# A change to a kernel

A Trainium2 kernel in Tile. Each change is traced through the code before it is run; then its result is given, and at the end why.

## The inputs

The reference program's inputs, by name, type and shape:

~~~text
L0_attn_hidden_states: float32 [8, 256, 256]
L0_attn_Wq: float32 [2048, 256]
L0_attn_Wk: float32 [2048, 256]
L0_attn_Wv: float32 [2048, 256]
L0_attn_Wg: float32 [2048, 256]
L0_attn_Wo: float32 [256, 2048]
L0_attn_Ws1: float32 [16, 256]
L0_attn_Ws2: float32 [1024, 16]
L0_attn_bs2: float32 [1024]
L0_attn_g_norm_weight: float32 [128]
L0_ffn_gate_W_packed: int32 [2048, 128]
L0_ffn_gate_scales: float32 [2048, 8]
L0_ffn_up_W_packed: int32 [2048, 128]
L0_ffn_up_scales: float32 [2048, 8]
L0_ffn_down_W_packed: int32 [256, 1024]
L0_ffn_down_scales: float32 [256, 64]
~~~

## The kernel

This version passes the check below.

~~~python
from collections import deque
from contextlib import ExitStack
import numpy as np
import concourse.bass as bass
import concourse.tile as tile
from concourse import mybir
from concourse._compat import with_exitstack
from concourse.masks import make_identity, make_upper_triangular
F32 = mybir.dt.float32
I32 = mybir.dt.int32
AF = mybir.ActivationFunctionType
ALU = mybir.AluOpType
AX = mybir.AxisListType
PSUM = bass.MemoryType.PSUM
P = 128
B, T, D = 8, 256, 256
H, DK, M = 16, 128, 64
MLP = 2048
NQ = MLP // 32 // 8
NTOK = B * T
G = 512
NG = NTOK // G
TC = G // P
EPS = 1e-5
CLAMP = 32.0
SCALE = DK ** -0.5
GELU_C = 0.7978845608028654
GELU_A = 0.044715
@with_exitstack
def layer_kernel(ctx: ExitStack, tc: tile.TileContext, a: dict, out: bass.AP):
    nc = tc.nc
    const = ctx.enter_context(tc.tile_pool(name="const", bufs=1))
    ps_p = ctx.enter_context(tc.tile_pool(name="ps", bufs=8, space=PSUM))
    ln = ctx.enter_context(tc.tile_pool(name="ln", bufs=1))
    ff = ctx.enter_context(tc.tile_pool(name="ff", bufs=2))
    aw = ctx.enter_context(tc.tile_pool(name="aw", bufs=2))
    p1 = ctx.enter_context(tc.tile_pool(name="p1", bufs=1))
    p2 = ctx.enter_context(tc.tile_pool(name="p2", bufs=2))
    def bank():
        return ps_p.tile([P, 512], F32, tag="ps", name="ps")
    res = const.tile([P, NTOK // P, D], F32, tag="res", name="res")
    xT = const.tile([P, 2, NTOK], F32, tag="xT", name="xT")
    ident = const.tile([P, P], F32, tag="ident", name="ident")
    mask = const.tile([P, 3 * P], F32, tag="mask", name="mask")
    tri, ones = mask[:, 0:P], mask[:, P : 2 * P]
    nhalf = const.tile([P, TC], F32, tag="nhalf", name="nhalf")
    bm2 = const.tile([P, 1], F32, tag="bm2", name="bm2")
    bm6 = const.tile([P, 1], F32, tag="bm6", name="bm6")
    cos = const.tile([P, T], F32, tag="cos", name="cos")
    sin = const.tile([P, T], F32, tag="sin", name="sin")
    w_s1 = const.tile([P, 2, 16], F32, tag="w_s1", name="w_s1")
    w_s2 = const.tile([17, H * M], F32, tag="w_s2", name="w_s2")
    gw = const.tile([P, 1], F32, tag="gw", name="gw")
    w_o = const.tile([P, H, D], F32, tag="w_o", name="w_o")
    w_gate = const.tile([P, 2, MLP], F32, tag="w_gate", name="w_gate")
    w_up = const.tile([P, 2, MLP], F32, tag="w_up", name="w_up")
    w_down = const.tile([P, 2, MLP], F32, tag="w_down", name="w_down")
    w_dn = w_down.rearrange("p n (c d) -> p (n c) d", d=D)
    steps = [(g, hp) for g in range(NG) for hp in range(H // 2)]
    wts = {}
    def load_x(g):
        nc.sync.dma_start(
            out=res[:, g * TC : (g + 1) * TC, :],
            in_=a["x"][g * G : (g + 1) * G, :].rearrange("(i p) d -> p i d", p=P),
        )
    def load_w(n):
        w = aw.tile([P, 4, 2, 2 * DK], F32, tag="wts", name="wts")
        for k in range(0, 4, 2):
            nc.sync.dma_start(out=w[:, k : k + 2], in_=a["wqkvg"][steps[n][1]][:, k : k + 2])
        wts[n] = w
    load_x(0)
    nc.sync.dma_start(out=w_s1.rearrange("p c f -> p (c f)"), in_=a["ws1"])
    nc.sync.dma_start(out=w_s2[0:16, :], in_=a["ws2"])
    nc.sync.dma_start(out=w_s2[16:17, :], in_=a["bs2"])
    load_w(0)
    nc.sync.dma_start(out=cos, in_=a["cos"])
    nc.sync.dma_start(out=sin, in_=a["sin"])
    load_w(1)
    make_identity(nc, ident)
    nc.gpsimd.memset(ones, 1.0)
    make_upper_triangular(nc, mask[:, 0:P])
    make_upper_triangular(nc, mask[:, 2 * P : 3 * P])
    nc.gpsimd.memset(nhalf, -0.5)
    nc.gpsimd.memset(bm2, -2.0)
    nc.gpsimd.memset(bm6, -6.0)
    ctx.enter_context(tc.manual_schedule())
    def norm(g):
        st = ln.tile([P, TC, 6], F32, tag="st", name="st")
        mv = ln.tile([P, TC, 2], F32, tag="mv", name="mv")
        rstd = ln.tile([P, TC], F32, tag="rstd", name="rstd")
        for i in range(TC):
            nc.vector.bn_stats(st[:, i, :], res[:, g * TC + i, :])
            nc.vector.bn_aggr(mv[:, i, :], st[:, i, :])
        nc.vector.tensor_scalar(rstd, mv[:, :, 1], EPS, None, ALU.add)
        nc.gpsimd.tensor_tensor(rstd, rstd, nhalf, ALU.pow)
        for h in (0, 2):
            xn = ln.tile([P, 2, D], F32, tag="xn", name="xn")
            for i in range(2):
                nc.vector.tensor_scalar(
                    xn[:, i, :], res[:, g * TC + h + i, :], mv[:, h + i, 0:1],
                    rstd[:, h + i : h + i + 1], ALU.subtract, ALU.mult,
                )
            yield
            ps = bank()
            for c in range(2):
                for i in range(2):
                    nc.tensor.transpose(
                        ps[:, (2 * c + i) * P : (2 * c + i + 1) * P], xn[:, i, c::2], ident
                    )
            t = g * G + h * P
            nc.scalar.copy(xT[:, :, t : t + 2 * P], ps.rearrange("p (c t) -> p c t", c=2))
    LD, CH = 512, 256
    def decode():
        for name, w in (("gate", w_gate), ("up", w_up), ("down", w_down)):
            for l in range(0, MLP, LD):
                pks = ff.tile([P, LD], I32, tag="f", name="pk", bufs=8)
                scs = ff.tile([P, LD], F32, tag="f", name="sc", bufs=8)
                nc.sync.dma_start(out=pks, in_=a[name][:, l : l + LD])
                for r in range(8):
                    nc.sync.dma_start(
                        out=scs[16 * r : 16 * r + 16, :],
                        in_=a[name + "_s"][r : r + 1, l : l + LD].to_broadcast([16, LD]),
                    )
                for o in range(0, LD, CH):
                    part(pks[:, o : o + CH], scs[:, o : o + CH], w[:, :, l + o : l + o + CH])
                    yield
    def part(pk, sc, w):
        u = ff.tile([P, 2, CH], I32, tag="f", name="u", bufs=8)
        sg = ff.tile([P, 2, CH], I32, tag="f", name="sg", bufs=8)
        nc.vector.tensor_scalar(u[:, 0, :], pk, 7, None, ALU.bitwise_and)
        nc.vector.tensor_scalar(u[:, 1, :], pk, 4, 7, ALU.logical_shift_right, ALU.bitwise_and)
        nc.vector.tensor_scalar(sg[:, 0, :], pk, 8, 28, ALU.bitwise_and, ALU.logical_shift_left)
        nc.vector.tensor_scalar(sg[:, 1, :], pk, 128, 24, ALU.bitwise_and, ALU.logical_shift_left)
        ra = ff.tile([P, 2, CH], F32, tag="f", name="ra", bufs=8)
        rb = ff.tile([P, 2, CH], F32, tag="f", name="rb", bufs=8)
        nc.scalar.activation(ra, u, AF.Relu, bias=bm2, scale=0.5)
        nc.scalar.activation(rb, u, AF.Relu, bias=bm6)
        nc.gpsimd.tensor_tensor(ra, ra, rb, ALU.add)
        nc.vector.scalar_tensor_tensor(rb, u, 0.5, ra, ALU.mult, ALU.add)
        nc.gpsimd.tensor_tensor(rb, rb, sc.unsqueeze(1).to_broadcast([P, 2, CH]), ALU.mult)
        nc.vector.tensor_tensor(w.bitcast(I32), rb.bitcast(I32), sg, ALU.bitwise_xor)
    inter = {}
    left = [MLP // P // 4 + H // 2 // 2] * NG
    def added(g, i):
        done[g, i] = done.get((g, i), 0) + 1
        if done[g, i] == left[g]:
            t = g * TC + i
            nc.sync.dma_start(
                out=out[t * P : (t + 2) * P, :].rearrange("(i p) d -> p i d", p=P),
                in_=res[:, t : t + 2, :],
            )
    done = {}
    def ffn_block(g, n):
        gs = slice(g * G, (g + 1) * G)
        ns = slice(n * P, (n + 1) * P)
        pg = bank()
        for c in range(2):
            nc.tensor.matmul(
                pg, lhsT=w_gate[:, c, ns], rhs=xT[:, c, gs], start=c == 0, stop=c == 1
            )
        t = ff.tile([P, G], F32, tag="f", name="t", bufs=8)
        nc.scalar.activation(t, pg, AF.Square)
        nc.gpsimd.tensor_scalar(t, t, GELU_A, 1.0, ALU.mult, ALU.add)
        nc.vector.tensor_tensor(t, pg, t, ALU.mult)
        yield
        pu = bank()
        for c in range(2):
            nc.tensor.matmul(
                pu, lhsT=w_up[:, c, ns], rhs=xT[:, c, gs], start=c == 0, stop=c == 1
            )
        nc.scalar.activation(t, t, AF.Tanh, scale=GELU_C)
        nc.vector.scalar_tensor_tensor(t, t, 1.0, pg, ALU.add, ALU.mult)
        it = ff.tile([P, G], F32, tag="f", name="inter", bufs=8)
        nc.vector.scalar_tensor_tensor(it, t, 0.5, pu, ALU.mult, ALU.mult)
        inter[g, n] = it
    def ffn_down(g, q, i):
        ps = bank().rearrange("p (i d) -> p i d", i=2)
        for k in range(2):
            for n in range(4 * q, 4 * q + 4):
                nc.tensor.matmul(
                    ps[:, k, :], lhsT=inter[g, n][:, (i + k) * P : (i + k + 1) * P],
                    rhs=w_dn[:, n, :], start=n % 4 == 0, stop=n % 4 == 3,
                )
        r = res[:, g * TC + i : g * TC + i + 2, :]
        nc.vector.tensor_tensor(r, ps, r, ALU.add)
        added(g, i)
    def ffn():
        for g in range(NG):
            for q in range(4):
                for n in range(4 * q, 4 * q + 4):
                    yield from ffn_block(g, n)
                    yield
                for i in (0, 2):
                    ffn_down(g, q, i)
                    yield
    cos_b = cos.unsqueeze(1).to_broadcast([P, 2, T])
    sin_b = sin.unsqueeze(1).to_broadcast([P, 2, T])
    rTs = {}
    def load_wo():
        nc.sync.dma_start(out=gw, in_=a["gw"])
        for h in range(0, H, 4):
            nc.sync.dma_start(out=w_o[:, h : h + 4, :], in_=a["wo"][:, h : h + 4, :])
            nc.gpsimd.tensor_scalar(
                w_o[:, h : h + 4, :], w_o[:, h : h + 4, :], gw, 0.5, ALU.mult, ALU.mult
            )
    def low_rank(g):
        rT = p1.tile([17, G], F32, tag="rT", name="rT")
        nc.gpsimd.memset(rT, 1.0)
        ps = bank()
        for c in range(2):
            nc.tensor.matmul(
                ps[0:16, :], lhsT=w_s1[:, c, :], rhs=xT[:, c, g * G : (g + 1) * G],
                start=c == 0, stop=c == 1,
            )
        nc.scalar.copy(rT[0:16, :], ps[0:16, :])
        rTs[g] = rT
    def rope(w, gs, tag):
        ps = bank()
        for c in range(2):
            nc.tensor.matmul(ps, lhsT=w[:, c, :], rhs=xT[:, c, gs], start=c == 0, stop=c == 1)
        y = p2.tile([P, 2, T], F32, tag=tag, name=tag)
        z = p2.tile([P, 2, T], F32, tag="z", name="z")
        pv = ps.rearrange("p (b t) -> p b t", b=2)
        nc.scalar.copy(z[0:64], pv[64:128])
        nc.scalar.copy(z[64:128], pv[0:64])
        nc.vector.tensor_tensor(y, pv, cos_b, ALU.mult)
        nc.gpsimd.tensor_tensor(z, z, sin_b, ALU.mult)
        nc.gpsimd.tensor_tensor(y, y, z, ALU.add)
        return y
    def project(n, to):
        g, hp = steps[n]
        gs = slice(g * G, (g + 1) * G)
        ms = slice(hp * P, (hp + 1) * P)
        w, rT = wts[n], rTs[g]
        es = to["es"] = p2.tile([P, TC, P], F32, tag="es", name="es")
        esT = to["esT"] = p2.tile([P, G], F32, tag="esT", name="esT")
        enz = to["enz"] = p2.tile([P, TC, P], F32, tag="enz", name="enz")
        ps = bank()
        for i in range(TC):
            nc.tensor.matmul(
                ps[:, i * P : (i + 1) * P], lhsT=rT[:, i * P : (i + 1) * P], rhs=w_s2[:, ms],
                start=True, stop=True,
            )
        nc.vector.tensor_scalar(
            es.rearrange("p i m -> p (i m)"), ps, CLAMP, -CLAMP, ALU.min, ALU.max
        )
        nc.scalar.activation(es, es, AF.Exp)
        yield
        to["q"], to["k"] = [], []
        for j in range(2):
            js = slice(j * DK, (j + 1) * DK)
            to["q"].append(rope(w[:, 0, :, js], gs, "q"))
            yield
            to["k"].append(rope(w[:, 1, :, js], gs, "k"))
            yield
            if j == 0:
                ps = bank().rearrange("p (i m) -> p i m", m=P)
                nc.tensor.matmul(ps[:, 0::2, :], lhsT=tri, rhs=es[:, 0::2, :], start=True, stop=True)
                nc.tensor.matmul(ps[:, 1::2, :], lhsT=ones, rhs=es[:, 0::2, :], start=True, stop=False)
                nc.tensor.matmul(ps[:, 1::2, :], lhsT=tri, rhs=es[:, 1::2, :], start=False, stop=True)
                for i in range(TC):
                    nc.vector.reciprocal(enz[:, i, :], ps[:, i, :])
                yield
        v = to["v"] = p2.tile([P, TC, 2 * DK], F32, tag="v", name="v")
        sg = to["sg"] = p2.tile([P, TC, 2 * DK], F32, tag="sgate", name="sgate")
        for which in (2, 3):
            for i in range(0, TC, 2):
                ps = bank().rearrange("p (i d) -> p i d", i=2)
                for k in range(2):
                    tt = slice(g * G + (i + k) * P, g * G + (i + k + 1) * P)
                    for c in range(2):
                        nc.tensor.matmul(
                            ps[:, k, :], lhsT=xT[:, c, tt], rhs=w[:, which, c, :],
                            start=c == 0, stop=c == 1,
                        )
                if which == 2:
                    nc.scalar.copy(v[:, i : i + 2, :], ps)
                else:
                    s = sg[:, i : i + 2, :]
                    nc.scalar.activation(s, ps, AF.Tanh, scale=0.5)
                    nc.vector.scalar_tensor_tensor(s, s, 1.0, ps, ALU.add, ALU.mult)
                yield
        ps = bank()
        nc.tensor.matmul(ps, lhsT=w_s2[:, ms], rhs=rT, start=True, stop=True)
        nc.vector.tensor_scalar(esT, ps, CLAMP, -CLAMP, ALU.min, ALU.max)
        nc.scalar.activation(esT, esT, AF.Exp)
        yield
    def attend(es, esT, enz, v, sg, q, k, ogT):
        ats = {}
        for j in range(2):
            for b in range(2):
                ps = bank()
                nc.tensor.matmul(
                    ps[:, 0:T], lhsT=k[j][:, b, 0:P], rhs=q[j][:, b, :], start=True, stop=True
                )
                nc.tensor.matmul(
                    ps[:, T : T + P], lhsT=k[j][:, b, P:T], rhs=q[j][:, b, P:T],
                    start=True, stop=True,
                )
                at = p2.tile([P, 3 * P], F32, tag="at", name="at", bufs=5)
                nc.vector.tensor_tensor(at, ps[:, 0 : 3 * P], mask, ALU.mult)
                ats[j, b] = at
        yield 0.08
        ok = bank().rearrange("p (i m) -> p i m", m=P)
        for j in range(2):
            for b in range(2):
                at, mj = ats[j, b], slice(j * M, (j + 1) * M)
                nc.tensor.matmul(
                    ok[:, 2 * b, mj], lhsT=at[:, 0:P], rhs=es[:, 2 * b, mj],
                    start=True, stop=True,
                )
                nc.tensor.matmul(
                    ok[:, 2 * b + 1, mj], lhsT=at[:, P : 2 * P], rhs=es[:, 2 * b, mj],
                    start=True, stop=False,
                )
                nc.tensor.matmul(
                    ok[:, 2 * b + 1, mj], lhsT=at[:, 2 * P : 3 * P], rhs=es[:, 2 * b + 1, mj],
                    start=False, stop=True,
                )
        pr = p1.tile([P, TC * 2, M], F32, tag="pr", name="pr")
        prf = pr.rearrange("p k m -> p (k m)")
        enzf = enz.rearrange("p i m -> p (i m)")
        mx = p2.tile([P, TC * 2], F32, tag="mx", name="mx")
        sm = p2.tile([P, TC * 2], F32, tag="smx", name="smx")
        nc.vector.tensor_tensor(prf, ok.rearrange("p i m -> p (i m)"), enzf, ALU.mult)
        nc.vector.tensor_reduce(mx, pr, AX.X, ALU.max)
        nc.gpsimd.tensor_tensor(
            pr, pr, mx.unsqueeze(2).to_broadcast([P, TC * 2, M]), ALU.subtract
        )
        nc.scalar.activation(prf, prf, AF.Exp, scale=SCALE)
        yield 0.2
        nc.vector.tensor_reduce(sm, pr, AX.X, ALU.add)
        nc.vector.reciprocal(sm, sm)
        nc.gpsimd.tensor_tensor(prf, prf, enzf, ALU.mult)
        nc.vector.tensor_tensor(
            pr, pr, sm.unsqueeze(2).to_broadcast([P, TC * 2, M]), ALU.mult
        )
        yield 0.2
        ps = bank()
        for i in range(TC):
            nc.tensor.transpose(ps[:, i * P : (i + 1) * P], prf[:, i * P : (i + 1) * P], ident)
        prT = p1.tile([P, G], F32, tag="prT", name="prT")
        nc.scalar.copy(prT, ps)
        yield 0.08
        wt = {}
        for b in range(2):
            for j in range(2):
                mj, t0 = slice(j * M, (j + 1) * M), b * T
                ps = bank()
                nc.tensor.matmul(
                    ps[:, 0:T], lhsT=esT[mj, t0 : t0 + P], rhs=prT[mj, t0 : t0 + T],
                    start=True, stop=True,
                )
                nc.tensor.matmul(
                    ps[:, T : T + P], lhsT=esT[mj, t0 + P : t0 + T], rhs=prT[mj, t0 + P : t0 + T],
                    start=True, stop=True,
                )
                wt[j, b] = p2.tile([P, 3 * P], F32, tag="at", name="wt", bufs=5)
                nc.vector.tensor_tensor(wt[j, b], ps[:, 0 : 3 * P], mask, ALU.mult)
        yield 0.08
        ogs = []
        for j in range(2):
            po = bank().rearrange("p (i d) -> p i d", d=DK)
            for b in range(2):
                w = wt[j, b]
                v0 = v[:, 2 * b, j * DK : (j + 1) * DK]
                v1 = v[:, 2 * b + 1, j * DK : (j + 1) * DK]
                nc.tensor.matmul(po[:, 2 * b, :], lhsT=w[:, 0:P], rhs=v0, start=True, stop=True)
                nc.tensor.matmul(
                    po[:, 2 * b + 1, :], lhsT=w[:, P : 2 * P], rhs=v0, start=True, stop=False
                )
                nc.tensor.matmul(
                    po[:, 2 * b + 1, :], lhsT=w[:, 2 * P : 3 * P], rhs=v1, start=False, stop=True
                )
            ss = p2.tile([P, TC], F32, tag="ss", name="ss")
            og = p2.tile([P, TC, DK], F32, tag="og", name="og")
            for i in range(TC):
                nc.scalar.activation(
                    og[:, i, :], po[:, i, :], AF.Square, accum_out=ss[:, i : i + 1]
                )
            nc.vector.tensor_scalar(ss, ss, 1.0 / DK, EPS, ALU.mult, ALU.add)
            nc.gpsimd.tensor_tensor(ss, ss, nhalf, ALU.pow)
            for i in range(TC):
                nc.vector.scalar_tensor_tensor(
                    og[:, i, :], po[:, i, :], ss[:, i : i + 1],
                    sg[:, i, j * DK : (j + 1) * DK], ALU.mult, ALU.mult,
                )
            ogs.append(og)
            yield (0.06, 0.16)[j]
        for j in range(2):
            ps = bank()
            for i in range(TC):
                nc.tensor.transpose(ps[:, i * P : (i + 1) * P], ogs[j][:, i, :], ident)
            to = p2.tile([P, G], F32, tag="ogT", name="ogT", bufs=5)
            nc.scalar.copy(to, ps)
            ogT.append(to)
            yield (0.06, 0.08)[j]
    def close(g, hp, ogT):
        for i in range(0, TC, 2):
            ps = bank().rearrange("p (i d) -> p i d", i=2)
            for k in range(2):
                for hh in range(4):
                    nc.tensor.matmul(
                        ps[:, k, :], lhsT=ogT[hh][:, (i + k) * P : (i + k + 1) * P],
                        rhs=w_o[:, (hp // 2) * 4 + hh, :], start=hh == 0, stop=hh == 3,
                    )
            r = res[:, g * TC + i : g * TC + i + 2, :]
            nc.vector.tensor_tensor(r, ps, r, ALU.add)
            added(g, i)
            yield
    N = len(steps)
    DEC, FIRST = 3, 8
    LAST = 18
    banks = NG * (MLP // P * 2 + 8)
    decoding, feeding = decode(), ffn()
    fed = 0
    for _ in norm(0):
        pass
    low_rank(0)
    ready = {}
    for _ in project(0, ready):
        pass
    load_wo()
    ogT, closing = [], iter(())
    for n, (g, hp) in enumerate(steps):
        side = []
        following = {}
        if n + 1 < N:
            g1 = steps[n + 1][0]
            if n + 2 < N:
                load_w(n + 2)
            if hp == 0 and g + 1 < NG:
                load_x(g + 1)
            if hp == 5 and g + 1 < NG:
                norms = norm(g + 1)
                side += [norms] * 3
            if hp == 7:
                low_rank(g + 1)
            side += [project(n + 1, following)] * 11
        more = 0
        if n >= FIRST:
            more = (banks - LAST) * (n + 1 - FIRST) // (N - 1 - FIRST) - fed if n < N - 1 else banks - fed
            fed += more
        extra = [closing] * 2 + [feeding] * more
        if n < FIRST:
            extra += [decoding] * DEC
        closing = iter(())
        order = sorted(
            [((i + 0.5) / len(s), k, x) for k, s in enumerate((extra, side)) if s for i, x in enumerate(s)],
            key=lambda e: e[:2],
        )
        order = deque(x for _, _, x in order)
        total, share = len(order), 0.0
        for part_of in attend(**ready, ogT=ogT):
            share += part_of
            while order and total - len(order) < share * total - 1e-6:
                next(order.popleft(), None)
        while order:
            next(order.popleft(), None)
        if hp % 2 == 1:
            closing = close(g, hp, ogT)
            ogT = []
        ready = following
    for _ in closing:
        pass
def _tables():
    pos = np.arange(T, dtype=np.float32)
    inv = np.float32(1.0) / np.float32(10000.0) ** (
        np.arange(0, DK, 2, dtype=np.float32) / np.float32(DK)
    )
    ang = (pos[None, :] * inv[:, None].astype(np.float32)).astype(np.float32)
    c, s = np.cos(ang).astype(np.float32), np.sin(ang).astype(np.float32)
    return np.concatenate([c, c]), np.concatenate([-s, s])
def _layout(x):
    c = np.ascontiguousarray
    half = MLP // 2
    def pairs(ws):
        w = np.stack([w.T.reshape(P, 2, H // 2, 2 * DK) for w in ws])
        return c(w.transpose(3, 1, 0, 2, 4))
    def packed_in(w):
        return c(w.reshape(half, 2, -1).transpose(2, 1, 0).reshape(-1, MLP))
    cos, sin = _tables()
    n = {k: np.asarray(v) for k, v in x.items()}
    at, ff = "L0_attn_", "L0_ffn_"
    return {
        "x": c(n[at + "hidden_states"].reshape(NTOK, D)),
        "wqkvg": pairs([n[at + w] for w in ("Wq", "Wk", "Wv", "Wg")]),
        "wo": c(n[at + "Wo"].T.reshape(H, DK, D).transpose(1, 0, 2)),
        "ws1": c(n[at + "Ws1"].T.reshape(P, 32)),
        "ws2": c(n[at + "Ws2"].T),
        "bs2": c(n[at + "bs2"].reshape(1, H * M)),
        "gw": c(n[at + "g_norm_weight"].reshape(DK, 1)),
        "gate": packed_in(n[ff + "gate_W_packed"]),
        "gate_s": packed_in(n[ff + "gate_scales"]),
        "up": packed_in(n[ff + "up_W_packed"]),
        "up_s": packed_in(n[ff + "up_scales"]),
        "down": c(n[ff + "down_W_packed"].T.reshape(8, P, D).transpose(1, 0, 2).reshape(P, MLP)),
        "down_s": c(n[ff + "down_scales"].T.reshape(8, NQ, D).transpose(1, 0, 2).reshape(NQ, MLP)),
        "cos": c(cos),
        "sin": c(sin),
    }
def kernel(**inputs):
    import concourse.bacc as bacc
    from concourse.bass_utils import run_bass_kernel_spmd
    nc = bacc.Bacc("TRN2", target_bir_lowering=False, num_devices=1)
    arrays, aps = {}, {}
    for name, v in _layout(inputs).items():
        key = f"in_{name}_dram"
        arrays[key] = v
        aps[name] = nc.dram_tensor(key, v.shape, mybir.dt.from_np(v.dtype), kind="ExternalInput").ap()
    out = nc.dram_tensor("out_0_dram", (NTOK, D), F32, kind="ExternalOutput").ap()
    with tile.TileContext(nc) as tc:
        layer_kernel(tc, aps, out)
    r = run_bass_kernel_spmd(nc, [arrays], core_ids=[0])
    return r.results[0]["out_0_dram"].reshape(B, T, D)
~~~

## The check

Each version is built for the chip and then run in the instruction-level simulator with its race detector on. The run must end, and the outputs must be finite and agree with the reference within bounds. A version can fail by a data race, a semaphore race, a deadlock, NaN or inf, wrong values, a read of memory that it has not written, or a refusal by the build. The simulator fills memory that was never written with NaN and refuses most reads of bytes that still belong to an earlier tile. Tile gives a tile its slot at its first write; tiles of one tag take their slots in the order in which the code first writes them, while other ready work may be reordered; a deadlock over slots is found when the kernel is built.

## Change 1, to the kernel above

~~~diff
--- before.py
+++ after.py
@@ -1,4 +1,3 @@
-from collections import deque
 from contextlib import ExitStack
 import numpy as np
 import concourse.bass as bass
@@ -48,8 +47,9 @@
     bm6 = const.tile([P, 1], F32, tag="bm6", name="bm6")
     cos = const.tile([P, T], F32, tag="cos", name="cos")
     sin = const.tile([P, T], F32, tag="sin", name="sin")
-    w_s1 = const.tile([P, 2, 16], F32, tag="w_s1", name="w_s1")
-    w_s2 = const.tile([17, H * M], F32, tag="w_s2", name="w_s2")
+    w_s1 = const.tile([P, 2, 64], F32, tag="w_s1", name="w_s1")
+    w_s2 = const.tile([64, H * M], F32, tag="w_s2", name="w_s2")
+    one_at = const.tile([64, 1], F32, tag="one_at", name="one_at")
     gw = const.tile([P, 1], F32, tag="gw", name="gw")
     w_o = const.tile([P, H, D], F32, tag="w_o", name="w_o")
     w_gate = const.tile([P, 2, MLP], F32, tag="w_gate", name="w_gate")
@@ -70,8 +70,10 @@
         wts[n] = w
     load_x(0)
     nc.sync.dma_start(out=w_s1.rearrange("p c f -> p (c f)"), in_=a["ws1"])
-    nc.sync.dma_start(out=w_s2[0:16, :], in_=a["ws2"])
-    nc.sync.dma_start(out=w_s2[16:17, :], in_=a["bs2"])
+    nc.sync.dma_start(out=one_at, in_=a["one_at"])
+    for r in (0, 32):
+        nc.sync.dma_start(out=w_s2[r : r + 16, :], in_=a["ws2"])
+        nc.sync.dma_start(out=w_s2[r + 16 : r + 17, :], in_=a["bs2"])
     load_w(0)
     nc.sync.dma_start(out=cos, in_=a["cos"])
     nc.sync.dma_start(out=sin, in_=a["sin"])
@@ -204,15 +206,14 @@
                 w_o[:, h : h + 4, :], w_o[:, h : h + 4, :], gw, 0.5, ALU.mult, ALU.mult
             )
     def low_rank(g):
-        rT = p1.tile([17, G], F32, tag="rT", name="rT")
-        nc.gpsimd.memset(rT, 1.0)
+        rT = p1.tile([64, G], F32, tag="rT", name="rT")
         ps = bank()
         for c in range(2):
             nc.tensor.matmul(
-                ps[0:16, :], lhsT=w_s1[:, c, :], rhs=xT[:, c, g * G : (g + 1) * G],
+                ps[0:64, :], lhsT=w_s1[:, c, :], rhs=xT[:, c, g * G : (g + 1) * G],
                 start=c == 0, stop=c == 1,
             )
-        nc.scalar.copy(rT[0:16, :], ps[0:16, :])
+        nc.scalar.activation(rT, ps[0:64, :], AF.Identity, bias=one_at)
         rTs[g] = rT
     def rope(w, gs, tag):
         ps = bank()
@@ -227,24 +228,24 @@
         nc.gpsimd.tensor_tensor(z, z, sin_b, ALU.mult)
         nc.gpsimd.tensor_tensor(y, y, z, ALU.add)
         return y
-    def project(n, to):
+    def project_qk(n):
         g, hp = steps[n]
         gs = slice(g * G, (g + 1) * G)
         ms = slice(hp * P, (hp + 1) * P)
-        w, rT = wts[n], rTs[g]
+        w, rT, to = wts[n], rTs[g], of[n]
         es = to["es"] = p2.tile([P, TC, P], F32, tag="es", name="es")
-        esT = to["esT"] = p2.tile([P, G], F32, tag="esT", name="esT")
+        esT = to["esT"] = p2.tile([P, G], F32, tag="esT", name="esT", bufs=3)
         enz = to["enz"] = p2.tile([P, TC, P], F32, tag="enz", name="enz")
-        ps = bank()
+        ps, psT = bank(), bank()
         for i in range(TC):
+            ts = slice(i * P, (i + 1) * P)
+            nc.tensor.matmul(ps[:, ts], lhsT=rT[0:17, ts], rhs=w_s2[0:17, ms], start=True, stop=True)
             nc.tensor.matmul(
-                ps[:, i * P : (i + 1) * P], lhsT=rT[:, i * P : (i + 1) * P], rhs=w_s2[:, ms],
-                start=True, stop=True,
+                psT[:, ts], lhsT=w_s2[32:49, ms], rhs=rT[32:49, ts], start=True, stop=True
             )
-        nc.vector.tensor_scalar(
-            es.rearrange("p i m -> p (i m)"), ps, CLAMP, -CLAMP, ALU.min, ALU.max
-        )
-        nc.scalar.activation(es, es, AF.Exp)
+        for t, q in ((es.rearrange("p i m -> p (i m)"), ps), (esT, psT)):
+            nc.vector.tensor_scalar(t, q, CLAMP, -CLAMP, ALU.min, ALU.max)
+            nc.scalar.activation(t, t, AF.Exp)
         yield
         to["q"], to["k"] = [], []
         for j in range(2):
@@ -261,6 +262,9 @@
                 for i in range(TC):
                     nc.vector.reciprocal(enz[:, i, :], ps[:, i, :])
                 yield
+    def project_vg(n):
+        g, hp = steps[n]
+        w, to = wts[n], of[n]
         v = to["v"] = p2.tile([P, TC, 2 * DK], F32, tag="v", name="v")
         sg = to["sg"] = p2.tile([P, TC, 2 * DK], F32, tag="sgate", name="sgate")
         for which in (2, 3):
@@ -280,13 +284,9 @@
                     nc.scalar.activation(s, ps, AF.Tanh, scale=0.5)
                     nc.vector.scalar_tensor_tensor(s, s, 1.0, ps, ALU.add, ALU.mult)
                 yield
-        ps = bank()
-        nc.tensor.matmul(ps, lhsT=w_s2[:, ms], rhs=rT, start=True, stop=True)
-        nc.vector.tensor_scalar(esT, ps, CLAMP, -CLAMP, ALU.min, ALU.max)
-        nc.scalar.activation(esT, esT, AF.Exp)
-        yield
-    def attend(es, esT, enz, v, sg, q, k, ogT):
-        ats = {}
+    def scores(n):
+        q, k = of[n]["q"], of[n]["k"]
+        ats = of[n]["at"] = {}
         for j in range(2):
             for b in range(2):
                 ps = bank()
@@ -300,7 +300,8 @@
                 at = p2.tile([P, 3 * P], F32, tag="at", name="at", bufs=5)
                 nc.vector.tensor_tensor(at, ps[:, 0 : 3 * P], mask, ALU.mult)
                 ats[j, b] = at
-        yield 0.08
+    def softmax(n):
+        ats, es, enz = of[n]["at"], of[n]["es"], of[n]["enz"]
         ok = bank().rearrange("p (i m) -> p i m", m=P)
         for j in range(2):
             for b in range(2):
@@ -317,7 +318,7 @@
                     ok[:, 2 * b + 1, mj], lhsT=at[:, 2 * P : 3 * P], rhs=es[:, 2 * b + 1, mj],
                     start=False, stop=True,
                 )
-        pr = p1.tile([P, TC * 2, M], F32, tag="pr", name="pr")
+        pr = of[n]["pr"] = p1.tile([P, TC * 2, M], F32, tag="pr", name="pr")
         prf = pr.rearrange("p k m -> p (k m)")
         enzf = enz.rearrange("p i m -> p (i m)")
         mx = p2.tile([P, TC * 2], F32, tag="mx", name="mx")
@@ -328,21 +329,22 @@
             pr, pr, mx.unsqueeze(2).to_broadcast([P, TC * 2, M]), ALU.subtract
         )
         nc.scalar.activation(prf, prf, AF.Exp, scale=SCALE)
-        yield 0.2
         nc.vector.tensor_reduce(sm, pr, AX.X, ALU.add)
         nc.vector.reciprocal(sm, sm)
         nc.gpsimd.tensor_tensor(prf, prf, enzf, ALU.mult)
         nc.vector.tensor_tensor(
             pr, pr, sm.unsqueeze(2).to_broadcast([P, TC * 2, M]), ALU.mult
         )
-        yield 0.2
+    def turn(n):
+        prf = of[n]["pr"].rearrange("p k m -> p (k m)")
         ps = bank()
         for i in range(TC):
             nc.tensor.transpose(ps[:, i * P : (i + 1) * P], prf[:, i * P : (i + 1) * P], ident)
-        prT = p1.tile([P, G], F32, tag="prT", name="prT")
+        prT = of[n]["prT"] = p1.tile([P, G], F32, tag="prT", name="prT")
         nc.scalar.copy(prT, ps)
-        yield 0.08
-        wt = {}
+    def weights(n):
+        prT, esT = of[n]["prT"], of[n]["esT"]
+        wt = of[n]["wt"] = {}
         for b in range(2):
             for j in range(2):
                 mj, t0 = slice(j * M, (j + 1) * M), b * T
@@ -357,8 +359,9 @@
                 )
                 wt[j, b] = p2.tile([P, 3 * P], F32, tag="at", name="wt", bufs=5)
                 nc.vector.tensor_tensor(wt[j, b], ps[:, 0 : 3 * P], mask, ALU.mult)
-        yield 0.08
-        ogs = []
+    def outputs(n):
+        wt, v, sg = of[n]["wt"], of[n]["v"], of[n]["sg"]
+        ogs = of[n]["og"] = []
         for j in range(2):
             po = bank().rearrange("p (i d) -> p i d", d=DK)
             for b in range(2):
@@ -386,16 +389,18 @@
                     sg[:, i, j * DK : (j + 1) * DK], ALU.mult, ALU.mult,
                 )
             ogs.append(og)
-            yield (0.06, 0.16)[j]
+    def turn_back(n):
+        ogT = of[n]["ogT"] = []
         for j in range(2):
             ps = bank()
             for i in range(TC):
-                nc.tensor.transpose(ps[:, i * P : (i + 1) * P], ogs[j][:, i, :], ident)
-            to = p2.tile([P, G], F32, tag="ogT", name="ogT", bufs=5)
+                nc.tensor.transpose(ps[:, i * P : (i + 1) * P], of[n]["og"][j][:, i, :], ident)
+            to = p2.tile([P, G], F32, tag="ogT", name="ogT", bufs=4)
             nc.scalar.copy(to, ps)
             ogT.append(to)
-            yield (0.06, 0.08)[j]
-    def close(g, hp, ogT):
+    def close(n):
+        g, hp = steps[n]
+        ogT = of[n - 1]["ogT"] + of[n]["ogT"]
         for i in range(0, TC, 2):
             ps = bank().rearrange("p (i d) -> p i d", i=2)
             for k in range(2):
@@ -409,58 +414,69 @@
             added(g, i)
             yield
     N = len(steps)
+    of = {n: {} for n in range(N)}
     DEC, FIRST = 3, 8
-    LAST = 18
     banks = NG * (MLP // P * 2 + 8)
+    weight = [0.0] * FIRST + [1.0] * (N - 1 - FIRST) + [1.5, 2.0]
     decoding, feeding = decode(), ffn()
     fed = 0
     for _ in norm(0):
         pass
     low_rank(0)
-    ready = {}
-    for _ in project(0, ready):
+    for _ in project_qk(0):
         pass
     load_wo()
-    ogT, closing = [], iter(())
-    for n, (g, hp) in enumerate(steps):
+    closing = iter(())
+    for n in range(N + 1):
         side = []
-        following = {}
+        if n + 2 < N:
+            load_w(n + 2)
+        if n < N:
+            g, hp = steps[n]
+            if g + 1 < NG:
+                if hp == 0:
+                    load_x(g + 1)
+                if hp == 5:
+                    side += [norm(g + 1)] * 3
+                if hp == 7:
+                    low_rank(g + 1)
         if n + 1 < N:
-            g1 = steps[n + 1][0]
-            if n + 2 < N:
-                load_w(n + 2)
-            if hp == 0 and g + 1 < NG:
-                load_x(g + 1)
-            if hp == 5 and g + 1 < NG:
-                norms = norm(g + 1)
-                side += [norms] * 3
-            if hp == 7:
-                low_rank(g + 1)
-            side += [project(n + 1, following)] * 11
-        more = 0
-        if n >= FIRST:
-            more = (banks - LAST) * (n + 1 - FIRST) // (N - 1 - FIRST) - fed if n < N - 1 else banks - fed
-            fed += more
-        extra = [closing] * 2 + [feeding] * more
-        if n < FIRST:
-            extra += [decoding] * DEC
+            side += [project_qk(n + 1)] * 6
+        if n < N:
+            side += [project_vg(n)] * 4
+        upto = round(banks * sum(weight[: n + 1]) / sum(weight))
+        extra = [closing] * 2 + [feeding] * (upto - fed) + [decoding] * (DEC * (n < FIRST))
+        fed = upto
         closing = iter(())
-        order = sorted(
-            [((i + 0.5) / len(s), k, x) for k, s in enumerate((extra, side)) if s for i, x in enumerate(s)],
-            key=lambda e: e[:2],
-        )
-        order = deque(x for _, _, x in order)
-        total, share = len(order), 0.0
-        for part_of in attend(**ready, ogT=ogT):
-            share += part_of
-            while order and total - len(order) < share * total - 1e-6:
-                next(order.popleft(), None)
-        while order:
-            next(order.popleft(), None)
-        if hp % 2 == 1:
-            closing = close(g, hp, ogT)
-            ogT = []
-        ready = following
+        mixed = [((i + 0.5) / len(x), k, x[i]) for k, x in enumerate((extra, side)) for i in range(len(x))]
+        order = [x for _, _, x in sorted(mixed, key=lambda e: e[:2])]
+        sent = 0
+        def fill(share):
+            nonlocal sent
+            upto = round(share * len(order))
+            for x in order[sent:upto]:
+                next(x, None)
+            sent = max(sent, upto)
+        if n < N:
+            scores(n)
+        fill(0.12)
+        if n:
+            turn(n - 1)
+        fill(0.2)
+        if n < N:
+            softmax(n)
+        fill(0.4)
+        if n:
+            weights(n - 1)
+        fill(0.52)
+        if n:
+            outputs(n - 1)
+        fill(0.9)
+        if n:
+            turn_back(n - 1)
+        fill(1.0)
+        if n and (n - 1) % 2 == 1:
+            closing = close(n - 1)
     for _ in closing:
         pass
 def _tables():
@@ -486,7 +502,8 @@
         "x": c(n[at + "hidden_states"].reshape(NTOK, D)),
         "wqkvg": pairs([n[at + w] for w in ("Wq", "Wk", "Wv", "Wg")]),
         "wo": c(n[at + "Wo"].T.reshape(H, DK, D).transpose(1, 0, 2)),
-        "ws1": c(n[at + "Ws1"].T.reshape(P, 32)),
+        "ws1": c(np.pad(n[at + "Ws1"].T.reshape(P, 2, 1, 16), [(0, 0)] * 3 + [(0, 16)]).repeat(2, 2).reshape(P, 128)),
+        "one_at": (np.arange(64) % 32 == 16).astype(np.float32).reshape(64, 1),
         "ws2": c(n[at + "Ws2"].T),
         "bs2": c(n[at + "bs2"].reshape(1, H * M)),
         "gw": c(n[at + "g_norm_weight"].reshape(DK, 1)),
~~~

### Trace

1. The diff, hunk by hunk.
 - `deque` import dropped.
 - `w_s1` becomes [128,2,64], `w_s2` [64,1024], and `one_at` [64,1] is new.
 - DMAs write `w_s2` rows 0-16 and 32-48, and `one_at`.
 - `low_rank`: `rT` grows from 17 to 64 rows, the memset is dropped, and one activation with `bias=one_at` is used.
 - `project` splits into `project_qk(n)`, with `esT` bufs=3 and two banks at its start, and `project_vg(n)`.
 - `attend` splits into `scores`, `softmax`, `turn`, `weights`, `outputs` and `turn_back`; `ogT` goes from bufs 5 to 4. Tiles pass through `of[n]`.
 - `close(n)` takes `of[n-1]` and `of[n]`.
 - The main loop runs N+1 = 33 trips, with qk one step ahead, vg in its own step and the tail one step behind.
 - Host side: padded and repeated `ws1`, and new `one_at`.

2. Low rank: is a row unwritten or misplaced? `ws1` reshapes to [128,2,1,16], pads to 32 and repeats on axis 2 to [128,2,2,32]. That is 128 columns, matching `p c f` with f=64. Output rows 0-15 and 32-47 hold the product; the others are zero. `one_at` is 1 at rows 16 and 48, so Identity plus bias yields the constant row. All 64 rows of `rT` are written. `w_s2` rows 17-31 stay unwritten, but the reads are only `w_s2[0:17, ms]` and `w_s2[32:49, ms]`. Closed.

3. Operand legality: the second matmul starts both operands at partition 32, in one row group, with 17 rows. `ps` and `psT` are different tiles, hence different banks. The Trainium skill's PSUM page raises a collision for different row tiles in one bank; separate banks avoid it. A [64,1] SBUF bias is a legal pointer operand. Closed.

4. Rotating tiles.
 - `esT(n-1)` is read by `weights(n-1)` in trip n while `esT(n+1)` is written: three live, three slots.
 - `es` and `enz` of n end in `softmax(n)`, leaving n and n+1 live in two slots.
 - `q`/`k` of n are read by `scores(n)` at the head of trip n, before the qk(n+1) items.
 - `v`/`sg`: n-1 and n live, two slots.
 - `at`: four `at` are read in `softmax(n)` before `weights(n-1)` writes four `wt`.
 - `pr`: `turn(n-1)` comes before `softmax(n)`.
 - `ogT`: for a pair ending at m, the close runs as the first two extras of trip m+2, before `turn_back(m+1)`. Four slots suffice.
 - `rT`: group g's last reader is `project_qk(8g+7)`, in trip 8g+6; `low_rank(g+1)` is in trip 8g+7.
 All close.

5. Generator counts: qk yields six times (es, q0, k0, enz, q1, k1) against `* 6`; vg four against `* 4`; norm needs three nexts and gets three; decode has 3×4×2 = 24 parts against 3×8. `feeding` starts at trip 8, since `weight` is zero before that. Closed.

6. Weight tile: `wts` has two slots, and `load_w(n + 2)` stands at the head of trip n. Earlier all of `project(n)` lay in trip n-1, so the slot of `wts[n]` already had all its readers ahead. Now `project_vg(n)`, with `w = wts[n]`, runs in trip n behind that load. Tile n+2 takes tile n's slot, so the first DMA of `load_w(n+2)` must wait for the fourth vg item. Does anything before that item depend on work behind the waiting DMA?

7. Order in trips below 8. `extra` is `[closing] * 2` plus `[decoding] * 3`, five entries at .1, .3, .5, .7, .9. Without norm, `side` has ten at .05 to .95. Merged indices: decoding at 7, 10 and 13; vg at 9, 11, 12 and 14. `fill(0.4)` ends before index 6, `fill(0.52)` before round(7.8)=8, and `fill(0.9)` before round(13.5)=14. So `outputs(n-1)` comes after the decoding at index 7, and `turn_back(n-1)` comes before the last vg at index 14.

8. Decode DMAs: odd decode calls issue `nc.sync.dma_start(out=pks, ...)` on the same sync queue, behind `load_w(n+2)`. Each part then begins with a vector op reading `pk`.

9. Trip 0: decode call 1 at index 7 stalls vector and scalar on `pks`, which waits behind `load_w(2)`. The tensor engine still has k1 and four vg pieces to issue, five banks of eight, and none of those matmuls reads a stalled result. There is no `turn_back` when n=0. The last vg can issue, `wts[0]` is freed and the load proceeds. No cycle here on per-engine order.

10. Trip 1: calls 4, 5, 6. Only call 5, at index 10, issues a DMA. `outputs(0)` was emitted after index 7, so the ops writing `og` stand ahead of call 5. `turn_back(0)` can run. Afterwards two vg pieces, two `turn_back` banks and the last vg make five banks. This trip also gets through.

11. Trip 2: calls 7, 8, 9. Call 7 at index 7 is odd and opens a new `pks`. The sync queue holds `load_w(4)` and then this `pks` DMA.
 - `load_w(4)` needs `wts[2]` released by `project_vg(2)`, whose final matmuls are at index 14.
 - On the tensor queue these stand behind `turn_back(1)`, whose transposes read `of[n]["og"][j]`.
 - `og` gets its final values from the vector `scalar_tensor_tensor` ops in `outputs(1)`, emitted after call 7.
 - Those stand in the vector queue behind call 7's `nc.vector.tensor_scalar(u[:, 0, :], pk, ...)`, which waits for `pks`.
 - `pks` stands behind `load_w(4)`.
 The ring closes: sync, vector, tensor, sync.

12. Can spare buffers break it? The second `wts` slot holds `wts[3]`, which `project_vg(3)` reads only in the next trip. More PSUM banks do not help, since the `og` dependence is on data. Only moving the decode DMA ahead of the blocked load would escape. The code enters `tc.manual_schedule()` before this loop, which points to written order on each queue; how strictly the builder holds it is not visible. If order is held globally rather than per queue, trip 0 already stalls at `load_w(2)`, with the same kind of failure.

13. Weighing: values, rows, banks and the other tags close. The fault met first is the slot wait of `load_w(n + 2)` on `project_vg(n)`, certain by trip 2 if queues keep written order. The forecast is a deadlock, most likely reported at the build; the remaining chance of passing lies in the builder moving ready sync DMAs past the blocked load.

Verdict before the run: it deadlocks (chance of passing: 17 in 100).

### Result

The version deadlocked.

~~~text
DeadlockException: Deadlock detected!
Tile wts_713 (needed by I-714, InstDMACopy from kernel.py::69) is waiting for a slot of tag 'wts' (without tag= or offset=, a tile's tag is its name) of pool 'aw' (bufs=2); all of that tag's slots are held by wts_236, wts_441.
If the tiles on a line above must be live at the same time, raise bufs= for their tag or give some of them another tag.
  line 529, in kernel: with tile.TileContext(nc) as tc:
~~~

## Trying a fix

Step 11 found it. By the spacing of the numbers, wts_713 is likely the tile of `load_w(4)` at the head of trip 2, and the holders wts_236 and wts_441 are `wts[2]` and `wts[3]`. The load has to follow the last `project_vg(n)` item.

~~~diff
--- before.py
+++ after.py
@@ -430,6 +430,4 @@
     for n in range(N + 1):
         side = []
-        if n + 2 < N:
-            load_w(n + 2)
         if n < N:
             g, hp = steps[n]
@@ -476,4 +474,6 @@
             turn_back(n - 1)
         fill(1.0)
+        if n + 2 < N:
+            load_w(n + 2)
         if n and (n - 1) % 2 == 1:
             closing = close(n - 1)
~~~

After `fill(1.0)` every reader of `wts[n]` stands ahead of `load_w(n + 2)`, so its slot wait points only backward; the decode DMAs of the trip no longer stand behind it. `project_qk(n + 2)` reads the tile in trip n+1, after the load. No space is added: a third slot would need 8 KiB, and about 1.5 KiB is free. The other tags also rotate backward. A hidden fault in the new row-32 matmuls or PSUM use remains the main risk. Chance of passing: 88 in 100.

The patched version passed the check.

The run confirms that the ring is gone and that values and races stay within the check; the patched version was not run on a chip. It cures the fault: each slot's last reader is written before its refill. With two slots the load could not start before the last `project_vg(n)` item in either version, so the patch takes away no overlap with the work before that item; the load now also stands behind the trip's other DMAs on its queue. Reading wts_713 as `load_w(4)` rests on counted spacing, and no run tested the count of free SBUF.

## Why change 1 failed

The rule that decides is that, with written order kept on each queue, a load into a rotating slot must be written behind every reader of the tile it replaces. Otherwise whatever follows the load on its DMA queue must feed nothing ahead of that reader. It comes from the two buffers of `wts` and the load's wait for a slot when both are held, which also holds up whatever follows it on its queue. Before the change, trip n−1 held all readers of `wts[n]`.

On a chip. The build stops while the instructions are being ordered, so no program exists and nothing reaches a chip.

The trace in hindsight. One sentence of step 12 is too narrow: "Only moving the decode DMA ahead of the blocked load would escape." The patched version does put the trip's decode DMAs ahead, by moving the load. A third `wts` slot, if SBUF had room, would also have ended the wait, since `load_w(4)` would take the slot of tile 1, whose last reader is written in trip 1. Step 11 decided it, on the merged indices of step 7, which recount as stated: decoding at 7, 10 and 13, the last vg at 14. Counting tiles and instructions in written order gives 205 from `load_w(2)` to `load_w(3)` and 272 to `load_w(4)`, the spacing of the message's tiles. That bears out steps 9 and 10, and settles step 12's doubt: global order would have stopped at `load_w(2)`, and the build did not move ready DMAs past the blocked load.

To carry over. When a change moves a tile's last reader to a later trip under a manual schedule, check whether a prefetch into the same slot is now written before that reader, and if it is, trace what queues behind the blocked load on its DMA queue, through every engine, back to that reader.
